# A change to a kernel

A Trainium2 kernel in Tile. Each change is traced through the code before it is run; then its result is given, and at the end why.

## The inputs

From the reference program:

~~~python
kernel_name = 'mk_gnn_resnorm_d4_gnn_r16_8f65f5'
~~~

The reference program's inputs, by name, type and shape:

~~~text
x: float32 [6250, 256]
src: int32 [106250]
dst: int32 [106250]
edge_type_16: int32 [106250]
edge_type_32: int32 [106250]
edge_weight1: float32 [106250, 1]
L0_gnn_W_l: float32 [256, 256]
L0_gnn_b_l: float32 [256]
L0_gnn_W_r: float32 [256, 256]
L0_gnn_gamma: float32 [256]
L0_gnn_beta: float32 [256]
L1_gnn_relvectors: float32 [16, 256]
L1_gnn_w_ih: float32 [768, 256]
L1_gnn_w_hh: float32 [768, 256]
L1_gnn_b_ih: float32 [768]
L1_gnn_b_hh: float32 [768]
L2_gnn_bases: float32 [8, 256, 256]
L2_gnn_w_comp: float32 [32, 8]
L3_gnn_W_qkv: float32 [256, 768]
L3_gnn_W_o: float32 [256, 256]
L3_gnn_ln1_g: float32 [256]
L3_gnn_ln1_b: float32 [256]
L3_gnn_W_i: float32 [256, 1024]
L3_gnn_W_out2: float32 [1024, 256]
L3_gnn_ln2_g: float32 [256]
L3_gnn_ln2_b: float32 [256]
~~~

## The kernel

This version passes the check below. Parts that the changes do not touch are left out, as marked.

~~~python
from contextlib import ExitStack
import numpy as np
import concourse.bass as bass
import concourse.tile as tile
from concourse import mybir
from concourse._compat import with_exitstack
F32 = mybir.dt.float32
F32R = mybir.dt.float32r
BF16 = mybir.dt.bfloat16
I32 = mybir.dt.int32
AF = mybir.ActivationFunctionType
ALU = mybir.AluOpType
AX = mybir.AxisListType
SP = (mybir.EngineType.SP,)
DVE = (mybir.EngineType.DVE,)
# ... lines 16 to 19 left out
K = 15
LB = 48
STEP = 128 * K - LB
# ... lines 23 to 31 left out
class _Gnn:
    def __init__(self, ctx, tc, a):
        self.ctx, self.tc, self.nc, self.a = ctx, tc, tc.nc, a
    def setup(self):
        nc, a = self.nc, self.a
        cp = self.cp = self.ctx.enter_context(self.tc.tile_pool(name="const", bufs=1))
        dp = self.ctx.enter_context(self.tc.tile_pool(name="dram", bufs=1, space=DRAM))
# ... lines 39 to 43 left out
        self.pick = dp.tile([G * 4, 128, 2, 4, 128], BF16, name="pick")
        self.keys = dp.tile([1, LB + NSORT], F32, name="keys")
        xs = self.xstack = ExitStack()
        ep = self.ep = xs.enter_context(self.tc.tile_pool(name="early", bufs=1))
# ... lines 48 to 70 left out
        with self.tc.tile_pool(name="setup", bufs=1) as sp:
# ... lines 72 to 76 left out
        with self.tc.tile_pool(name="setup2", bufs=1) as sp:
# ... lines 78 to 105 left out
    def node0(self, g):
        return self.nc.values_load(self.ngi[0:1, g:g + 1], engines=SP, min_val=0, max_val=N,
# ... lines 108 to 111 left out
    def norm_stats(self, pool, y, eps):
        nc = self.nc
        n = y.shape[0]
        st = pool.tile([128, 6], F32, name="st")[0:n]
        nc.vector.bn_stats(st, y)
        mv = pool.tile([128, 2], F32, name="mv")[0:n]
        nc.vector.bn_aggr(mv, st)
# ... lines 119 to 131 left out
    def layer0(self, background):
# ... lines 133 to 135 left out
        with ExitStack() as ctx:
            pool = lambda n, b, **k: ctx.enter_context(tc.tile_pool(name=n, bufs=b, **k))
# ... lines 138 to 153 left out
            for g in range(G):
# ... lines 155 to 157 left out
                pa = ps.tile([128, D + 1], F32, name="pa")
                for j in range(_kg(g)):
# ... lines 160 to 162 left out
                    S = sp.tile([128, 128], F32, name="S")
                    nc.vector.tensor_scalar(S, self.iof, self.rel[:, g, j:j + 1], None, ALU.is_equal)
                    nc.tensor.matmul(pa, S, t, start=j == 0, stop=j == _kg(g) - 1)
                rd = sm.tile([128, 1], F32, name="rd")
                nc.vector.tensor_scalar(rd, pa[:, D:D + 1], 1.0, None, ALU.max)
                nc.vector.reciprocal(rd, rd)
                mean = wk.tile([128, D], F32, name="mean")
                nc.scalar.activation(mean, pa[:, 0:D], AF.Copy, scale=rd)
# ... lines 171 to 174 left out
                nc.scalar.copy(mT, pt)
# ... lines 176 to 189 left out
                on = wk.tile([128, D], F32, name="on")
# ... lines 191 to 201 left out
            nc.vector.tensor_reduce(mu, sums, AX.X, ALU.add)
# ... lines 203 to 213 left out
            nc.vector.tensor_reduce(sq2, parts, AX.X, ALU.add)
# ... lines 215 to 226 left out
            for q in range(G // B3):
                rT = wk.tile([128, 2, B3, 128], F32, name="rT", bufs=3)
# ... lines 229 to 231 left out
                ys = wk.tile([128, B3, D], F32, name="ys", bufs=3)
                mvs = sm.tile([128, B3, 2], F32, name="mvs")
                for i in range(B3):
                    g = q * B3 + i
                    nr = self.node0(g)
                    xr = wk.tile([128, D], F32, name="xr", bufs=8)
# ... lines 238 to 242 left out
                    st = sm.tile([128, 6], F32, name="st")
                    nc.vector.bn_stats(st, ys[:, i])
                    nc.vector.bn_aggr(mvs[:, i], st)
                nc.scalar.activation(mvs[:, :, 1], mvs[:, :, 1], AF.Sqrt, bias=self.eps(1e-5))
                nc.vector.reciprocal(mvs[:, :, 1], mvs[:, :, 1])
                for i in range(B3):
# ... lines 249 to 251 left out
                    hl = wk.tile([128, 2, D], F32R, name="hl", bufs=6)
                    nc.scalar.copy(hl[:, 0], xg)
                    nc.vector.tensor_tensor(hl[:, 1], xg, hl[:, 0].bitcast(F32), ALU.subtract)
                    st = nc.gpsimd.indirect_dma_start(
                        out=self.t1, out_offset=bass.IndirectOffsetOnAxis(ap=self.rows[:, g:g + 1], axis=0),
                        in_=hl.rearrange("p h d -> p (h d)").bitcast(F32), in_offset=None)
                    tc.declare_no_dep(st.ins, group="t1", reason="rows of another group")
                    tc.add_to_no_dep_group("t1", st.ins)
                    self.scattered.append(st.ins.name)
    def layer1(self):
        nc, tc, a = self.nc, self.tc, self.a
        with ExitStack() as ctx:
            pool = lambda n, b, **k: ctx.enter_context(tc.tile_pool(name=n, bufs=b, **k))
            wp, sp, wk, sm = pool("l1w", 1), pool("l1s", 10), pool("l1k", 2), pool("l1m", 4)
            gp = pool("l1g", 12)
# ... lines 267 to 283 left out
            nc.scalar.copy(RW[0:16, 0:512], prw[0:16])
            nc.scalar.copy(RW[0:16, 512:768], prn[0:16, 0])
# ... lines 286 to 296 left out
            for g in range(G):
# ... lines 298 to 302 left out
                pa = ps.tile([128, D], F32, name="pa", bufs=2)
                pc = ps.tile([16, 128], F32, name="pc")
                for j in range(kg):
                    t = gp.tile([128, 2, D], F32, name="t")
# ... lines 307 to 311 left out
                    S = sp.tile([128, 128], F32R, name="S")
                    nc.vector.tensor_scalar(S, self.iof, self.rel[:, g, j:j + 1], None, ALU.is_equal)
                    Sb = sp.tile([128, 128], BF16, name="Sb")
                    nc.vector.tensor_scalar(Sb, self.iof, self.rel[:, g, j:j + 1], None, ALU.is_equal)
                    for h in range(2):
                        nc.tensor.matmul(pa, S, t[:, h].bitcast(F32R), start=j == 0 and h == 0,
# ... lines 318 to 320 left out
                nc.scalar.copy(red, pa)
                ct = cts[g % 2]
                nc.scalar.copy(ct[0:16], pc)
# ... lines 324 to 330 left out
                nc.scalar.copy(T, pt)
# ... lines 332 to 359 left out
    def windows(self):
# ... lines 361 to 363 left out
        with self.tc.tile_pool(name="winp", bufs=1) as sp:
# ... lines 365 to 371 left out
    def layer2(self):
        nc, tc, a = self.nc, self.tc, self.a
        self.windows()
        with ExitStack() as ctx:
            pool = lambda n, b, **k: ctx.enter_context(tc.tile_pool(name=n, bufs=b, **k))
            wp, wk, sm = pool("l2w", 1), pool("l2k", 2), pool("l2m", 4)
            gp = pool("l2g", 16)
# ... lines 379 to 396 left out
            for g in range(G):
                nr = self.node0(g)
                kg = _kg(g)
                _, ws = nc.values_load_multi_w_load_instructions(
                    self.wini[0:1, g, 0:kg], engines=DVE, min_val=0, max_val=128,
# ... lines 402 to 411 left out
                nc.vector.tensor_reduce(cf[:, 0:kg], pcf[:, 0:kg].rearrange("p j c b -> p j b c"), AX.X, ALU.add)
# ... lines 413 to 421 left out
                nc.scalar.copy(z.rearrange("p h b n -> p (h b n)"), zero.to_broadcast([128, NZ]))
                for j in range(kg):
                    t = gp.tile([128, D], F32, name="t")
                    self.gather(t, self.t2[0:N], self.src[:, g, j:j + 1])
                    pz = ps.tile([128, 2, 8, 16], F32, name="pz", bufs=3)
# ... lines 427 to 445 left out
                nc.scalar.copy(T, pt)
# ... lines 447 to 449 left out
                pq = ps.tile([128, D], F32, name="pt")
                for h in range(2):
                    nc.tensor.matmul(pq, T[:, h], Wqkv[:, h, 0:D], start=h == 0, stop=h == 1)
                kv = wk.tile([128, 2 * D], F32, name="kv")
                nc.scalar.copy(kv, pk)
                nc.vector.tensor_tensor(xq[:, 1], xq[:, 0], b2, ALU.add)
                qh = xq[:, 2:4].bitcast(F32R)
                nc.scalar.copy(qh[:, 0], pq)
                nc.vector.tensor_tensor(qh[:, 1], pq, xq[:, 2], ALU.subtract)
                nc.sync.dma_start(self.kv[bass.ds(nr, 128), :], kv)
                nc.sync.dma_start(self.xq[bass.ds(nr, 128), :], xq.rearrange("p h d -> p (h d)"))
    def sort(self):
        nc, tc, a = self.nc, self.tc, self.a
        W = NSORT // 128
        with tc.tile_pool(name="sort", bufs=1) as sp, tc.tile_pool(name="sortp", bufs=2, space=PSUM) as pp:
# ... lines 465 to 483 left out
            yield
# ... lines 485 to 491 left out
            def transpose():
                for q in range(W // 512):
# ... lines 494 to 496 left out
                    nc.scalar.copy(buf[1 - cur][:, q * 512:(q + 1) * 512], pt.rearrange("p a b -> p (a b)"))
            for k in range(1, 18):
# ... lines 499 to 510 left out
                yield
                m = k - 1
                if k > 10:
                    transpose()
                    cur = 1 - cur
                    yield
                    while m >= 7:
# ... lines 518 to 520 left out
                        yield
                    transpose()
                    cur = 1 - cur
                    yield
                while m >= 0:
# ... lines 526 to 528 left out
                    yield
# ... lines 530 to 533 left out
            yield from self.by_source(buf, pp)
            self.sorted = True
            while self.sorted:
                yield
    def by_source(self, buf, pp):
        nc, tc = self.nc, self.tc
        cp = self.cp
        idx = self.idx3 = cp.tile([128, G, K], I32, name="idx3")
        rel = self.rel3 = self.ep.tile([128, G, K], F32, name="rel3")
        n3i = self.n3i = cp.tile([1, G + 1], I32, name="n3i")
        step = self.step = cp.tile([128, G, K], F32, name="step")
        self.ends = cp.tile([128, G, 2, K], BF16, name="ends")
        keys = self.keys.bitcast(I32)
        at = lambda off, ap: bass.AP(tensor=keys.tensor, offset=keys.offset + off, ap=ap)
        with tc.tile_pool(name="bysrc", bufs=1) as sp:
            ef, f = (b[:, 0:G * K].rearrange("p (g j) -> p g j", g=G) for b in buf)
            ek, t = ef.bitcast(I32), f.bitcast(I32)
            nc.sync.dma_start(ek, at(0, [[K, 128], [STEP, G], [1, K]]))
            nk = sp.tile([128, G], I32, name="nk")
            nc.sync.dma_start(nk, at(LB, [[0, 128], [STEP, G]]))
            yield
            nc.vector.tensor_scalar(t, ek, 0x1FFF, None, ALU.bitwise_and)
            nc.vector.tensor_copy(f, t)
            nc.vector.tensor_scalar(f, f, float(N - 1), None, ALU.min)
            nc.vector.tensor_copy(idx, f)
            yield
            nc.vector.tensor_scalar(ek, ek, 13, 0x1FFF, ALU.logical_shift_right, ALU.bitwise_and)
            nc.vector.tensor_copy(ef, ek)
            nc.vector.tensor_scalar(nk, nk, 13, 0x1FFF, ALU.logical_shift_right, ALU.bitwise_and)
            n3 = self.n3 = cp.tile([128, G + 1], F32, name="n3")
            nc.vector.tensor_copy(n3[:, 0:G], nk)
            nc.vector.memset(n3[:, 0:1], 0.0)
            nc.vector.memset(n3[:, G:G + 1], float(N))
            nc.vector.tensor_copy(n3i, n3[0:1])
            yield
            nc.vector.tensor_tensor(rel, ef, n3[:, 0:G, None].to_broadcast([128, G, K]), ALU.subtract)
            yield
            nc.vector.memset(step[:, :, 0], -BIG)
            nc.vector.tensor_tensor(step[:, :, 1:], rel[:, :, 1:], rel[:, :, 0:K - 1], ALU.not_equal)
            nc.vector.tensor_scalar(step[:, :, 1:], step[:, :, 1:], -BIG, None, ALU.mult)
            yield
            for i, j in ((0, 0), (1, K - 1)):
                nc.vector.tensor_tensor(f, rel, rel[:, :, j:j + 1].to_broadcast([128, G, K]), ALU.not_equal)
                nc.vector.tensor_scalar(self.ends[:, :, i], f, -BIG, None, ALU.mult)
                yield
            ft = sp.tile([G, 2, 128], F32, name="ft")
            for i, j in ((0, 0), (1, K - 1)):
                col = sp.tile([128, G], F32, name=f"col{i}")
                nc.vector.tensor_copy(col, rel[:, :, j])
                pt = pp.tile([128, 4, 128], F32, name="pt")[0:G, 0]
                nc.tensor.transpose(pt, col, self.ident)
                nc.scalar.copy(ft[:, i], pt)
            R = sp.tile([G, 129], F32, name="R")
            nc.vector.memset(R, 1.0)
            nc.vector.tensor_tensor(R[:, 1:128], ft[:, 1, 0:127], ft[:, 0, 1:128], ALU.not_equal)
            one = sp.tile([G, 128], F32, name="one")
            nc.vector.tensor_tensor(one, ft[:, 0], ft[:, 1], ALU.not_equal)
            L = sp.tile([G, 4, 128], F32, name="L")
            nc.vector.tensor_copy(L[:, 0], R[:, 0:128])
            nc.vector.tensor_copy(L[:, 1], R[:, 1:129])
            nc.vector.tensor_copy(L[:, 2:4], L[:, 0:2])
            nc.vector.tensor_tensor(L[:, 2, 1:128], L[:, 2, 1:128], one[:, 0:127], ALU.add)
            nc.vector.tensor_tensor(L[:, 3, 0:127], L[:, 3, 0:127], one[:, 1:128], ALU.add)
            nc.vector.tensor_scalar(L, L, -BIG, None, ALU.mult)
            nc.sync.dma_start(self.lanes, L)
        yield
        self.check_sources()
    def pickers(self, g, ps, wk):
        nc = self.nc
        for q in range(4):
            n4 = min(4, K - 4 * q)
            st = wk.tile([128, 2, 4, 128], BF16, name="st")
            pS = ps.tile([128, 4, 128], BF16, name="pS")
            for i in range(n4):
                c = 4 * q + i
                nc.vector.tensor_scalar(st[:, 0, i], self.iof, self.rel3[:, g, c:c + 1], None, ALU.is_equal)
                nc.tensor.transpose(pS[:, i], st[:, 0, i], self.identb)
            nc.scalar.copy(st[:, 1, 0:n4], pS[:, 0:n4])
            nc.sync.dma_start(self.pick[g * 4 + q][:, :, 0:n4], st[:, :, 0:n4])
    def layer3(self):
        nc, tc, a = self.nc, self.tc, self.a
        B3 = 3
        NQ = -(-K // 4)
        self.eps(1e-12)
# ... lines 618 to 624 stand in the diff
            Wi = wp.tile([128, 2, 1024], F32, name="Wi")
            nc.scalar.dma_start(Wi, a["Wi"].rearrange("(h p) o -> p h o", p=128))
            Wu = wp.tile([128, 8, D], F32, name="Wu")
            nc.scalar.dma_start(Wu, a["Wu"].rearrange("(h p) o -> p h o", p=128))
            ln1 = wp.tile([128, 2, 2], F32, name="ln1")
            nc.scalar.dma_start(ln1, a["ln1"])
            g2 = wp.tile([128, D], F32, name="g2")
            nc.scalar.dma_start(g2, _bc(a["ln2"][0:1]))
            steps, carry = [], []
            for i in range(2):
                steps.append(wp.tile([128, 8 * K + 1], F32, name=f"steps{i}"))
                nc.vector.memset(steps[i][:, 8 * K:], -BIG)
                carry.append(wp.tile([8, 2, 128], F32, name=f"carry{i}"))
                nc.vector.memset(carry[i], -BIG)
            flat = lambda v: v.rearrange("p h j -> p (h j)")
            heads = lambda v: v.rearrange("p (h d) -> p h d", h=8)
            def row(g):
                return nc.values_load(self.n3i[0:1, g:g + 1], engines=SP, min_val=0, max_val=N,
                                      skip_runtime_bounds_check_because=CHECKED)
            def scores(g, o):
                Q = wk.tile([128, 2, D], F32, name="Q", bufs=3)
# ... lines 646 to 652 stand in the diff
                    o["t"].append(t)
# ... lines 654 to 667 stand in the diff
                        pq = ps.tile([128, 2, D], F32, name="pq", bufs=2)
# ... lines 669 to 679 stand in the diff
                src = self.lanes[g]
                nc.sync.dma_start(ln, bass.AP(tensor=src.tensor, offset=src.offset, ap=[[0, 8], [128, 4], [1, 128]]))
                st, ca = steps[g % 2], carry[g % 2]
                nc.scalar.copy(st[:, 0:8 * K].rearrange("p (h j) -> p h j", h=8),
                               self.step[:, g, None, :].to_broadcast([128, 8, K]))
                m1 = wk.tile([128, 8, K], F32, name="m1")
                nc.vector.tensor_tensor_scan(flat(m1), st[:, 0:8 * K], flat(s), -BIG, ALU.add, ALU.max)
                m = wk.tile([128, 8, K], F32, name="m")
                nc.vector.tensor_tensor_scan(flat(m)[:, ::-1], st[:, 1:][:, ::-1], flat(m1)[:, ::-1], -BIG, ALU.add, ALU.max)
# ... lines 689 to 694 stand in the diff
                nc.vector.tensor_tensor(ca[:, 0, 1:128], up[:, 0, 0:127], ln[:, 0, 1:128], ALU.add)
                nc.vector.tensor_tensor(ca[:, 1, 0:127], up[:, 1, 1:128], ln[:, 1, 0:127], ALU.add)
# ... lines 697 to 702 stand in the diff
                mm = wk.tile([128, 2, 8, K], F32, name="mm")
                nc.vector.tensor_tensor(mm, back[:, :, :, None].to_broadcast([128, 2, 8, K]),
                                        self.ends[:, g, :, None, :].to_broadcast([128, 2, 8, K]), ALU.add)
                for i in range(2):
                    nc.vector.tensor_tensor(m, m, mm[:, i], ALU.max)
                nc.vector.tensor_tensor(s, s, m, ALU.subtract)
# ... lines 709 to 726 stand in the diff
                nc.vector.tensor_tensor(heads(att), heads(pa[:, 0:D]), dn[:, :, None].to_broadcast([128, 8, 32]), ALU.mult)
                yield
            def stats(y, mv):
                st = sm.tile([128, 6], F32, name="st6")
                nc.vector.bn_stats(st, y)
                nc.vector.bn_aggr(mv, st)
            def root(mv, e):
                nc.scalar.activation(mv[:, :, 1], mv[:, :, 1], AF.Sqrt, bias=self.eps(e))
                nc.vector.reciprocal(mv[:, :, 1], mv[:, :, 1])
            def scale(out, y, mv):
                nc.vector.tensor_scalar(out, y, mv[:, 0:1], mv[:, 1:2], ALU.subtract, ALU.mult)
            def nodes(q, att):
                y = nk.tile([128, B3, D], F32, name="y")
                mv = sm.tile([128, B3, 2], F32, name="mv")
                xs = nk.tile([128, B3, 2, D], F32, name="xs")
                rows = [row(q * B3 + i) for i in range(B3)]
                for i in range(B3):
                    nc.sync.dma_start(xs[:, i].rearrange("p h d -> p (h d)"), self.xq[bass.ds(rows[i], 128), 0:2 * D])
                for i in range(B3):
                    pt = ps.tile([128, 2, 128], F32, name="pt")
                    for h in range(2):
                        nc.tensor.transpose(pt[:, h], att[:, i, h * 128:(h + 1) * 128], self.ident)
                    T = wk.tile([128, 2, 128], F32, name="T")
                    nc.scalar.copy(T, pt)
                    yield
# ... lines 752 to 757 stand in the diff
                root(mv, 1e-12)
# ... lines 759 to 764 stand in the diff
                    for h in range(2):
                        nc.scalar.activation(pre[:, h, i], pt[:, h], AF.Identity, bias=ln1[:, h, 1:2], scale=ln1[:, h, 0:1])
                    yield
                u = nk.tile([128, 8, B3, 128], F32, name="u")
                for c in range(8):
                    pi = ps.tile([128, B3, 128], F32, name="pi", bufs=2)
                    for h in range(2):
                        nc.tensor.matmul(pi.rearrange("p i n -> p (i n)"), Wi[:, h, c * 128:(c + 1) * 128],
                                         pre[:, h].rearrange("p i n -> p (i n)"), start=h == 0, stop=h == 1)
                    nc.scalar.activation(u[:, c], pi, AF.Gelu)
                    yield
                y2 = nk.tile([128, B3, D], F32, name="y2")
                mv2 = sm.tile([128, B3, 2], F32, name="mv2")
                for i in range(B3):
                    po = ps.tile([128, D], F32, name="po")
                    for c in range(8):
                        nc.tensor.matmul(po, u[:, c, i], Wu[:, c], start=c == 0, stop=False)
                        if c % 4 == 3:
                            yield
                    for h in range(2):
                        nc.tensor.matmul(po[:, h * 128:(h + 1) * 128], pre[:, h, i], self.ident, start=False, stop=h == 1)
                    nc.scalar.copy(y2[:, i], po)
                    stats(y2[:, i], mv2[:, i])
                    yield
                root(mv2, 1e-12)
                mv3 = sm.tile([128, B3, 2], F32, name="mv3")
                for i in range(B3):
                    v = y2[:, i]
                    nc.vector.scalar_tensor_tensor(v, v, mv2[:, i, 0:1], g2, ALU.subtract, ALU.mult)
                    nc.vector.scalar_tensor_tensor(v, v, mv2[:, i, 1:2], xs[:, i, 1], ALU.mult, ALU.add)
                    stats(v, mv3[:, i])
                    yield
                root(mv3, 1e-5)
                for i in range(B3):
# ... lines 799 to 804 stand in the diff
                new = iter(())
                if g < G:
                    o = {}
                    new = scores(g, o)
                k = 0
                while True:
                    live = next(new, "end") != "end"
                    more = next(old, "end") != "end"
                    k += 1
                    for _ in range(1):
                        next(nodal, None)
                    if not live and not more:
                        break
                if g and g <= G and g % B3 == 0:
                    for _ in nodal:
                        pass
                    nodal = nodes(g // B3 - 1, att)
                if g < G:
                    if g % B3 == 0:
                        att = nk.tile([128, B3, D], F32, name="att", bufs=2)
                    old = attend(g, o, att[:, g % B3])
                else:
                    old = iter(())
            for _ in nodal:
                pass
    def note(self, col, v, op=ALU.max):
        self.nc.vector.tensor_reduce(self.bad[0:v.shape[0], col:col + 1], v, AX.XY if len(v.shape) == 3 else AX.X, ALU.max)
    def check_destinations(self):
        nc, tc = self.nc, self.tc
        W = NSORT // 128
        with tc.tile_pool(name="chk", bufs=1) as sp:
            d = sp.tile([128, W + 1], I32, name="d")
            nc.scalar.dma_start(d, self.a["dstN"])
            t = sp.tile([128, W], F32, name="t")
            nc.vector.tensor_tensor(t, d[:, 0:W], d[:, 1:], ALU.is_gt)
            self.note(0, t)
            c = sp.tile([128, G], F32, name="c")
            nc.vector.tensor_scalar(c, self.cnt, 128.0, None, ALU.is_gt)
            self.note(1, c)
            l = sp.tile([1, G], F32, name="l")
            nc.vector.tensor_scalar(l, self.rel[0:1, :, 0], 0.0, None, ALU.is_equal)
            self.note(2, l)
            v = sp.tile([128, G, K], F32, name="v")
            nc.vector.tensor_tensor(v, self.rel, self.cnt[:, :, None].to_broadcast([128, G, K]), ALU.is_lt)
            w = sp.tile([128, G, K], F32, name="w")
            nc.vector.tensor_scalar(w, self.win, 15.5, None, ALU.is_gt)
            nc.vector.tensor_tensor(v, v, w, ALU.mult)
            self.note(3, v)
    def check_sources(self):
        nc, tc = self.nc, self.tc
        with tc.tile_pool(name="chk3", bufs=1) as sp:
            c = sp.tile([128, G], F32, name="c")
            nc.vector.tensor_tensor(c, self.n3[:, 1:], self.n3[:, 0:G], ALU.subtract)
            nc.vector.tensor_scalar(c, c, 128.0, None, ALU.is_gt)
            self.note(4, c)
            l = sp.tile([1, G], F32, name="l")
            nc.vector.tensor_scalar(l, self.rel3[0:1, :, 0], 0.0, None, ALU.is_equal)
            self.note(5, l)
    def verdict(self):
        nc, tc = self.nc, self.tc
        with tc.tile_pool(name="ver", bufs=1) as sp, tc.tile_pool(name="verp", bufs=1, space=PSUM) as pp:
            pv = pp.tile([8, 1], F32, name="pv")
            nc.tensor.matmul(pv, self.bad, self.ones, start=True, stop=True)
            col = sp.tile([8, 1], F32, name="col")
            nc.vector.tensor_copy(col, pv)
            pr = pp.tile([1, 8], F32, name="pr")
            nc.tensor.transpose(pr, col, self.ident[0:8, 0:8])
            one = sp.tile([1, 1], F32, name="one")
            nc.vector.tensor_reduce(one, pr, AX.X, ALU.add)
            self.verdict_i = self.cp.tile([1, 1], I32, name="verdict")
            nc.vector.tensor_copy(self.verdict_i, one)
        return nc.values_load(self.verdict_i, min_val=0, max_val=1 << 20, skip_runtime_bounds_check_because="a count")
    def general(self):
        nc, tc, a = self.nc, self.tc, self.a
        EC = -(-E // 128) * 128
        NB = -(-N // 128) * 128
        LASTN = N - (NB - 128)
        DUMP = NB
        TR = NB + 128
        with ExitStack() as ctx:
            pool = lambda n, b, **k: ctx.enter_context(tc.tile_pool(name=n, bufs=b, **k))
            wp, wk, ps = pool("gw", 1), pool("gk", 1), pool("gp", 1, space=PSUM)
# ... lines 887 to 904 left out
            def chunk(i, key):
# ... lines 906 to 917 left out
                nc.vector.tensor_reduce(r[:, 0:1], kb, AX.X, ALU.max)
# ... lines 919 to 979 left out
            def sage(i, n):
# ... lines 981 to 993 left out
                nc.vector.tensor_reduce(d[0:n], s[0:n], AX.X, ALU.add)
# ... lines 995 to 1098 left out
            with tc.For_i(0, EC, 128) as i:
# ... lines 1100 to 1104 left out
                nc.vector.tensor_reduce(s, heads(q[:, 0:D]), AX.X, ALU.add)
# ... lines 1106 to 1109 left out
                for h in range(8):
# ... lines 1111 to 1115 left out
                    nc.vector.tensor_reduce(m[:, h:h + 1], b, AX.X, ALU.max)
# ... lines 1117 to 1176 left out
def tile_gnn(ctx: ExitStack, tc: tile.TileContext, a: dict, stop=9):
    k = _Gnn(ctx, tc, a)
# ... lines 1179 to 1202 left out
def _layout(x, src, dst, edge_type_16, edge_type_32, edge_weight1, **w):
    src, dst = np.asarray(src), np.asarray(dst)
    pick = STEP * np.arange(G)[:, None] + np.arange(128 * K)[None]
    def slots(v, lo, hi):
        v = np.asarray(v).reshape(-1)
        v = np.concatenate([np.full(LB, lo, v.dtype), v, np.full(STEP * G + 128 * K - E, hi, v.dtype)])
        return v[pick].reshape(G, K, 128)
# ... lines 1210 to 1263 left out
~~~

## The check

Each version is built for the chip and then run in the instruction-level simulator with its race detector on. The run must end, and the outputs must be finite and agree with the reference within bounds. A version can fail by a data race, a semaphore race, a deadlock, NaN or inf, wrong values, a read of memory that it has not written, or a refusal by the build. The simulator fills memory that was never written with NaN and refuses most reads of bytes that still belong to an earlier tile. Tile gives a tile its slot at its first write; tiles of one tag take their slots in the order in which the code first writes them, while other ready work may be reordered; a deadlock over slots is found when the kernel is built.

## Change 1, to the kernel above

~~~diff
--- before.py
+++ after.py
@@ -618,7 +618,7 @@
         with ExitStack() as ctx:
             pool = lambda n, b, **k: ctx.enter_context(tc.tile_pool(name=n, bufs=b, **k))
             wp, wk, sm, nk = pool("l3w", 1), pool("l3k", 2), pool("l3m", 2), pool("l3n", 1)
-            gp = pool("l3g", 9)
+            gp = pool("l3g", 10)
             ps = pool("l3p", 1, space=PSUM)
             Wo = wp.tile([128, 2, D], F32, name="Wo")
             nc.scalar.dma_start(Wo, a["Wo"].rearrange("(h p) o -> p h o", p=128))
@@ -646,7 +646,8 @@
                 nc.sync.dma_start(Q.rearrange("p h d -> p (h d)"), self.xq[bass.ds(row(g), 128), 2 * D:])
                 Q = Q.bitcast(F32R)
                 s = o["s"] = wk.tile([128, 8, K], F32, name="s")
-                o["t"], o["S"] = [], []
+                o["t"] = []
+                STs, pairs = [], []
                 for q in range(NQ):
                     n4 = min(4, K - 4 * q)
                     t = gp.tile([128, 4, 2, D], F32, name="t")
@@ -654,14 +655,10 @@
                     for j in range(n4):
                         self.gather(t[:, j].rearrange("p h d -> p (h d)"), self.kv[0:N],
                                     self.idx3[:, g, 4 * q + j:4 * q + j + 1])
-                    st = wk.tile([128, 2, 4, 128], BF16, name="st", bufs=3)
-                    nc.sync.dma_start(st[:, :, 0:n4], self.pick[g * 4 + q][:, :, 0:n4])
-                    ST = wk.tile([128, 4, 128], F32R, name="ST", bufs=3)
-                    nc.scalar.copy(ST[:, 0:n4], st[:, 1, 0:n4])
-                    S = wk.tile([128, 4, 128], F32, name="S", bufs=6)
-                    nc.scalar.copy(S[:, 0:n4], st[:, 0, 0:n4])
-                    o["S"].append(S)
-                    yield
+                    st = wk.tile([128, 4, 128], BF16, name="st", bufs=3)
+                    nc.sync.dma_start(st[:, 0:n4], self.pick[g * 4 + q][:, 1, 0:n4])
+                    ST = wk.tile([128, 4, 128], F32R, name="ST")
+                    nc.scalar.copy(ST[:, 0:n4], st[:, 0:n4])
                     pr = wk.tile([128, 4, D], F32, name="pr")
                     for j2 in range(0, n4, 2):
                         n2 = min(2, n4 - j2)
@@ -669,11 +666,17 @@
                         for j in range(n2):
                             for h in range(2):
                                 nc.tensor.matmul(pq[:, j], ST[:, j2 + j], Q[:, h], start=h == 0, stop=h == 1)
-                        nc.vector.tensor_tensor(pr[:, j2:j2 + n2], pq[:, 0:n2], t[:, j2:j2 + n2, 0], ALU.mult)
+                        for f in pairs:
+                            f()
                         yield
-                    nc.vector.tensor_reduce(s[:, :, 4 * q:4 * q + n4].rearrange("p h j -> p j h"),
-                                            pr[:, 0:n4].rearrange("p j (h d) -> p j h d", h=8), AX.X, ALU.add)
-                    yield
+                        def multiply(pr=pr, pq=pq, t=t, j2=j2, n2=n2, q=q, n4=n4):
+                            nc.vector.tensor_tensor(pr[:, j2:j2 + n2], pq[:, 0:n2], t[:, j2:j2 + n2, 0], ALU.mult)
+                            if j2 + n2 == n4:
+                                nc.vector.tensor_reduce(s[:, :, 4 * q:4 * q + n4].rearrange("p h j -> p j h"),
+                                                        pr[:, 0:n4].rearrange("p j (h d) -> p j h d", h=8), AX.X, ALU.add)
+                        pairs = [multiply]
+                pairs[0]()
+                yield
             def attend(g, o, att):
                 s = o["s"]
                 ln = wk.tile([8, 4, 128], F32, name="ln")
@@ -689,6 +692,7 @@
                 pl = ps.tile([128, 512], F32, name="pl")
                 up = pl[0:8, 0:256].rearrange("p (i n) -> p i n", i=2)
                 back = pl[:, 256:272].rearrange("p (i n) -> p i n", i=2)
+                yield
                 nc.tensor.transpose(up[:, 0], m[:, :, K - 1], self.ident)
                 nc.tensor.transpose(up[:, 1], m[:, :, 0], self.ident)
                 yield
@@ -697,6 +701,7 @@
                 co = wk.tile([8, 2, 128], F32, name="co")
                 nc.vector.tensor_tensor_scan(co[:, 0], ln[:, 2], ca[:, 0], -BIG, ALU.add, ALU.max)
                 nc.vector.tensor_tensor_scan(co[:, 1][:, ::-1], ln[:, 3][:, ::-1], ca[:, 1][:, ::-1], -BIG, ALU.add, ALU.max)
+                yield
                 for i in range(2):
                     nc.tensor.transpose(back[:, i], co[:, i], self.ident[0:8, 0:8])
                 yield
@@ -709,18 +714,29 @@
                 nc.scalar.activation(s, s, AF.Exp, scale=1.0 / 32.0 ** 0.5)
                 yield
                 pa = ps.tile([128, D + 8], F32, name="pa")
+                late = []
                 for q, t in enumerate(o["t"]):
                     n4 = min(4, K - 4 * q)
                     vw = wk.tile([128, 4, D + 8], F32, name="vw")
                     w = s[:, :, 4 * q:4 * q + n4].rearrange("p h j -> p j h")
+                    sb = wk.tile([128, 4, 128], BF16, name="sb", bufs=3)
+                    nc.sync.dma_start(sb[:, 0:n4], self.pick[g * 4 + q][:, 0, 0:n4])
+                    S = wk.tile([128, 4, 128], F32, name="S")
+                    nc.scalar.copy(S[:, 0:n4], sb[:, 0:n4])
                     nc.scalar.copy(vw[:, 0:n4, D:], w)
                     nc.vector.tensor_tensor(vw[:, 0:n4, 0:D].rearrange("p j (h d) -> p j h d", h=8),
                                             t[:, 0:n4, 1].rearrange("p j (h d) -> p j h d", h=8),
                                             w[:, :, :, None].to_broadcast([128, n4, 8, 32]), ALU.mult)
-                    for j in range(n4):
-                        c = 4 * q + j
-                        nc.tensor.matmul(pa, o["S"][q][:, j], vw[:, j], start=c == 0, stop=c == K - 1)
+                    for f in late:
+                        f()
                     yield
+                    def add(q=q, vw=vw, n4=n4, S=S):
+                        for j in range(n4):
+                            c = 4 * q + j
+                            nc.tensor.matmul(pa, S[:, j], vw[:, j], start=c == 0, stop=c == K - 1)
+                    late = [add]
+                late[0]()
+                yield
                 dn = sm.tile([128, 8], F32, name="dn")
                 nc.vector.tensor_scalar(dn, pa[:, D:], 1e-30, None, ALU.max)
                 nc.vector.reciprocal(dn, dn)
@@ -752,6 +768,7 @@
                     po = ps.tile([128, D], F32, name="po")
                     for h in range(2):
                         nc.tensor.matmul(po, T[:, h], Wo[:, h], start=h == 0, stop=h == 1)
+                    yield
                     nc.vector.tensor_tensor(y[:, i], po, xs[:, i, 0], ALU.add)
                     stats(y[:, i], mv[:, i])
                     yield
@@ -759,6 +776,7 @@
                 pre = nk.tile([128, 2, B3, 128], F32, name="pre")
                 for i in range(B3):
                     scale(y[:, i], y[:, i], mv[:, i])
+                    yield
                     pt = ps.tile([128, 2, 128], F32, name="pt")
                     for h in range(2):
                         nc.tensor.transpose(pt[:, h], y[:, i, h * 128:(h + 1) * 128], self.ident)
@@ -799,6 +817,7 @@
                     scale(y2[:, i], y2[:, i], mv3[:, i])
                     nc.sync.dma_start(a["out"][bass.ds(rows[i], 128), :], y2[:, i])
                     yield
+            ctx.enter_context(tc.manual_schedule(engines={mybir.EngineType.PE, mybir.EngineType.DVE, mybir.EngineType.Activation}))
             old, nodal = iter(()), iter(())
             att = None
             for g in range(G + B3 + 1):
~~~

### Trace

1. Hunks in order.
 - `gp` goes from 9 to 10 buffers of tag `t`, `[128, 4, 2, D]` F32.
 - `scores` drops `o["S"]`. Its `st` becomes `[128, 4, 128]` BF16 read from `pick[...][:, 1, 0:n4]`, and `ST` falls from 3 buffers to the pool's 2. The multiply and reduce move into a closure `multiply`, run one pair late.
 - `attend` gains yields around the `up` and `back` transposes.
 - `attend` loads `sb` from `pick[...][:, 0, 0:n4]`, copies it to `S` (2 buffers), and runs the `pa` matmuls one q late through `add`.
 - `nodes` gains two yields: after the `po` matmuls and after `scale`.
 - `tc.manual_schedule` is entered over PE, DVE and Activation before the main loop.

2. Space. D is 256 (two halves of 128), so one `t` takes 4·2·256·4 = 8192 bytes per partition, and the tenth buffer adds 8192. `S` goes from 6·2048 to 2·2048, which is −8192. `ST` goes from 3·2048 to 2·2048, −2048. `st` goes from 3·2048 to 3·1024, −3072. `sb` adds 3·1024, +3072. The net is −2048 bytes, so SBUF does not grow. PSUM tags are unchanged: `pq` 2, `pi` 2, and `pl`, `pa`, `pt`, `po` one each, which makes 8 banks. `pq` is 2·256·4 = 2048 bytes, exactly one bank.

3. Are the `pick` halves the right ones? `pickers` writes `st[:, 0, i]` with the `is_equal` result and `st[:, 1, 0:n4]` with its transpose, then stores both under `self.pick[g * 4 + q][:, :, 0:n4]`. The old code took `ST` from half 1 and `S` from half 0. The new code loads half 1 for `ST` and half 0 for `S`. Both sides of each DMA are `[128, n4, 128]` BF16, so there is no cast. For q = 3, n4 = 3, and slot 3, which `pickers` does not write there, is not read. The ScalarE copies cast BF16 to F32R and F32 within SBUF, as the removed copies did.

4. The delayed multiply, by hand.
 - q=0, j2=0: matmuls fill pq#0, `pairs` is empty, yield, `pairs=[m0]`.
 - q=0, j2=2: matmuls fill pq#1, then m0 runs, yield, `pairs=[m1]`.
 - q=1, j2=0: pq#2 takes the slot of pq#0, whose only reader m0 was already issued. Then m1 runs, and since 2+2 equals n4=4 it also issues the reduce for q=0.
 - q=3: j2=2 gives n2=1, and 2+1 equals n4=3, so that closure will reduce.
 - After the loop, `pairs[0]()` runs it.
 All 8 closures run exactly once, because `pairs` is replaced after each call. Could a closure see a later `t`, `pr` or `q`? The defaults `pr=pr, pq=pq, t=t, j2=j2, n2=n2, q=q, n4=n4` bind them. `s` is assigned once per generator.

5. Does `pr` with 2 buffers survive the delay? The first write of pr(q) is its first multiply, issued after pq of q's second pair. The reduce of pr(q−1) was issued during the first pair of q. So pr(q+1) finds pr(q−1) finished with, and the order holds. ST(q) is read only by matmuls issued inside trip q, so two buffers are enough: ST(2)'s copy follows the matmuls on ST(0).

6. The delayed `pa` matmuls.
 - q=0: S0 and vw0 are written, `late` is empty, yield.
 - q=1: S1 and vw1 are written, then add0 issues c=0..3 with start at c=0.
 - q=2: S2 and vw2 take the slots of S0 and vw0. Their last readers, add0, are earlier in the code. Then add1 runs, c=4..7.
 - q=3: add2 runs, c=8..11. After the loop, `late[0]()` issues c=12..14, with stop at 14.
 The c values 0 to 14 each appear once and in order. `dn` reads `pa` only after that. The group has its bank to itself, so the bit-clearing by `first_mm` that the Trainium skill's PSUM page describes cannot reach it from the interleaved `pq`, `pl`, `pt`, `pi` or `po` matmuls.

7. Could fixed program order on three engines deadlock on slots? It is enough that each reused slot has its old tile's last access earlier in code order than the new first write.
 - `t`: number 4g+q needs 4g+q−10 released. For q=3 that is 4(g−2)+1, a tile of group g−2, whose `attend` was exhausted in iteration g−1.
 - `s`: s(g) needs s(g−2), released by the same `attend`.
 - `Q` has 3 buffers and is used only inside one `scores`.
 - `pl`, `pa`: only one `attend` is alive at a time, because the while loop ends only when both `new` and `old` are exhausted. The next `pl` therefore follows every use of the last.
 - `po`, `pt`, `pi`, `y`, `u`, `pre`, `y2`: these belong to `nodes`, which is drained by `for _ in nodal` before the next starts. The added yields separate the `po` matmuls from the add but keep the add before the next `po`.
 DMA writers of `st`, `sb`, `t` and `Q` wait on earlier readers. Every wait therefore points backwards in the code, and no cycle forms.

8. `att` with 2 buffers: block 0 is made at g=0 and filled by `attend` in iterations 1 to 3. `nodes(0, att)` is created at the end of g=3, before block 1's tile is made. It runs in iterations 4 to 6 and is drained at the end of 6. Block 2 is first written in iteration 7, after block 0's last transpose. Does the shorter `scores` (9 yields) starve `nodes`? The drain issues whatever remains, so the result is unaffected.

9. The new yields around `up` and `back`: `ca` reads `up` after the transposes, `co` is written by two scans before the yield, and `back` is transposed after it. Nothing else writes `pl` or that `ca` in between, since `nodes` touches neither. VectorE reads and PE writes of one bank are ordered by the dependency tracking on `pl`. The Trainium skill's VectorE page warns that same-engine read-after-write is not safe by issue order alone. The kernel is not in a critical section, so the generated semaphores still cover those cases.

10. `ctx.enter_context(tc.manual_schedule(...))` comes after the pools on the same stack, so it exits before they close. The printed lines show only a context manager taking an engine set. Weights, `steps` and `carry` are set up before it. SP and Pool, which carry the `values_load` calls and the gathers, are outside the set. The lines that call `layer3` are left out.

11. Weighing: no wrong index, missing producer or forward slot wait was found. The riskiest new accesses are the two-buffer `S` and `vw` under the one-trip delay with fixed order. They close because `for f in late: f()` issues add(q−1) before trip q+1 writes that slot. The remaining doubt lies in the `manual_schedule` call itself. A pass is expected.

Verdict before the run: it passes the check (chance of passing: 83 in 100).

### Result

The version passed the check.

## Why change 1 passed

A near version deadlocked:

~~~text
DeadlockException: Deadlock detected!
Tile st_37842 (needed by I-37843, InstDMACopy from kernel.py::659) is waiting for a slot of tag 'st' (without tag= or offset=, a tile's tag is its name) of pool 'l3k' (bufs=3); all of that tag's slots are held by st_37694, st_37734, st_37801.
Tile S_37698 (needed by I-37699, InstTensorCopy from kernel.py::663) is waiting for a slot of tag 'S' (without tag= or offset=, a tile's tag is its name) of pool 'l3k' (bufs=6); all of that tag's slots are held by S_37483, S_37514, S_37547, S_37577, S_37617, S_37658.
[cut]
~~~

From that version to this one (the hunks that bear on the fault; one other is left out):

~~~diff
--- before.py
+++ after.py
@@ -647,5 +647,5 @@
                 Q = Q.bitcast(F32R)
                 s = o["s"] = wk.tile([128, 8, K], F32, name="s")
-                o["t"], o["S"] = [], []
+                o["t"] = []
                 STs, pairs = [], []
                 for q in range(NQ):
@@ -656,11 +656,8 @@
                         self.gather(t[:, j].rearrange("p h d -> p (h d)"), self.kv[0:N],
                                     self.idx3[:, g, 4 * q + j:4 * q + j + 1])
-                    st = wk.tile([128, 2, 4, 128], BF16, name="st", bufs=3)
-                    nc.sync.dma_start(st[:, :, 0:n4], self.pick[g * 4 + q][:, :, 0:n4])
-                    ST = wk.tile([128, 4, 128], F32R, name="ST", bufs=3)
-                    nc.scalar.copy(ST[:, 0:n4], st[:, 1, 0:n4])
-                    S = wk.tile([128, 4, 128], F32, name="S", bufs=6)
-                    nc.scalar.copy(S[:, 0:n4], st[:, 0, 0:n4])
-                    o["S"].append(S)
+                    st = wk.tile([128, 4, 128], BF16, name="st", bufs=3)
+                    nc.sync.dma_start(st[:, 0:n4], self.pick[g * 4 + q][:, 1, 0:n4])
+                    ST = wk.tile([128, 4, 128], F32R, name="ST")
+                    nc.scalar.copy(ST[:, 0:n4], st[:, 0:n4])
                     pr = wk.tile([128, 4, D], F32, name="pr")
                     for j2 in range(0, n4, 2):
@@ -723,4 +720,8 @@
                     vw = wk.tile([128, 4, D + 8], F32, name="vw")
                     w = s[:, :, 4 * q:4 * q + n4].rearrange("p h j -> p j h")
+                    sb = wk.tile([128, 4, 128], BF16, name="sb", bufs=3)
+                    nc.sync.dma_start(sb[:, 0:n4], self.pick[g * 4 + q][:, 0, 0:n4])
+                    S = wk.tile([128, 4, 128], F32, name="S")
+                    nc.scalar.copy(S[:, 0:n4], sb[:, 0:n4])
                     nc.scalar.copy(vw[:, 0:n4, D:], w)
                     nc.vector.tensor_tensor(vw[:, 0:n4, 0:D].rearrange("p j (h d) -> p j h d", h=8),
@@ -730,8 +731,8 @@
                         f()
                     yield
-                    def add(q=q, vw=vw, n4=n4):
+                    def add(q=q, vw=vw, n4=n4, S=S):
                         for j in range(n4):
                             c = 4 * q + j
-                            nc.tensor.matmul(pa, o["S"][q][:, j], vw[:, j], start=c == 0, stop=c == K - 1)
+                            nc.tensor.matmul(pa, S[:, j], vw[:, j], start=c == 0, stop=c == K - 1)
                     late = [add]
                 late[0]()
~~~

The likeliest break was `S` under the fixed order of `manual_schedule`. In this version `attend` creates `S`, and `for f in late: f()` issues the matmuls on S(q−1) before trip q+1 writes a third `S`. Two slots are enough, since every wait points backwards in the code.

In the near version `scores` wrote `S` with `bufs=6` and `attend` of the same group read it, one iteration later. S at q=2 of a group needs the slot of q=0 of the group before. `next(new, "end")` reaches that copy in trip 5, while add0 comes in `attend`'s segment 7, after the `Exp` and the `vw` copies. Those are later instructions of ScalarE, and its order was fixed, so the copy waited on work queued behind it.

The message agrees: `S_37698` waits on six held tiles, four and then two (likely q=0 and q=1 of its own group). `st_37842` waits because the blocked copy would read one of the held `st` tiles (likely `st_37694`).

In the kernel before the change the same six slots stood without `manual_schedule`, and there `scores` had four yields per q and `attend` fewer: the copy at q=2 came in trip 9, while the q=0 matmuls came in `attend`'s segment 4, so the reader was already first in the code. The deciding rule comes from the code and the message: under a fixed engine order, a slot's release must not wait on work queued behind its reuse.

On a chip. No chip run of this version is shown, and a pass in the simulator leaves that open.

The trace in hindsight. Step 6 decided it: it ran `add` by hand and showed that the last reader of each `S` slot is issued before the slot is reused. Step 7 carried the same test to other tags.

The recount agrees: 8 multiply closures, 9 yields in `scores`, tile 4(g−2)+1 for `t` at q=3, and a net of −2048 bytes. The trace did not ask why `S` moved out of `scores`, the edge that the near version hit.

Step 10 left the behaviour of `manual_schedule` and the lines that call `layer3` open. The pass settles that the build accepts the call and finds no cycle with it. Whether `bufs` 9 would also pass here is not run.

To carry over. When generators are interleaved under a fixed engine order, find for each shared tag the trip in which a slot is rewritten and the trip in which its last reader is issued; the reader must not be, or wait on, work that is queued behind the rewrite.
